# A change to a kernel

A Trainium2 kernel in raw Bass. Each change is traced through the code before it is run; then its result is given, and at the end why.

## The inputs

The reference program's inputs, by name, type and shape:

~~~text
x: float32 [32, 128, 256]
ctx_1024: float32 [32, 128, 256]
L0_xattn_w_q: float32 [256, 256]
L0_xattn_b_q: float32 [256]
L0_xattn_w_k: float32 [256, 256]
L0_xattn_b_k: float32 [256]
L0_xattn_w_v: float32 [256, 256]
L0_xattn_b_v: float32 [256]
L0_xattn_w_o: float32 [256, 256]
L0_xattn_b_o: float32 [256]
L0_ffn_router: float32 [256, 8]
L0_ffn_experts_gate: float32 [8, 256, 128]
L0_ffn_experts_up: float32 [8, 256, 128]
L0_ffn_experts_down: float32 [8, 128, 256]
L0_ffn_shared_gate: float32 [256, 256]
L0_ffn_shared_up: float32 [256, 256]
L0_ffn_shared_down: float32 [256, 256]
L1_xattn_rel_emb: float32 [1024, 16]
L1_xattn_wq: float32 [256, 256]
L1_xattn_bq: float32 [256]
L1_xattn_wk: float32 [256, 256]
L1_xattn_bk: float32 [256]
L1_xattn_wv: float32 [256, 256]
L1_xattn_bv: float32 [256]
L1_xattn_wo: float32 [256, 256]
L1_xattn_bo: float32 [256]
L1_ffn_w1: float32 [1024, 256]
L1_ffn_conv_w: float32 [1024, 1, 3]
L1_ffn_conv_b: float32 [1024]
L1_ffn_w2: float32 [256, 1024]
~~~

## The kernel

This version passes the check below. Parts that the changes do not touch are left out, as marked.

~~~python
import math
from contextlib import ExitStack
import concourse.bass as bass
from concourse import mybir
from concourse.alu_op_type import AluOpType as ALU
F32 = mybir.dt.float32
BF16 = mybir.dt.bfloat16
F16 = mybir.dt.float16
ACT = mybir.ActivationFunctionType
X = mybir.AxisListType.X
P = 128
D = 256
C = D // P
# ... lines 14 to 18 left out
PARTS = 3
ROWS = 6 * DK
NE = 8
DE = 128
HID = 1024
HC = HID // P
HALF = HID // 2
ACT_SCALE = 2.0 ** 10
TAP_SCALE = 2.0 ** 13
# ... lines 28 to 47 left out
def lay_out(nc, ctx, net):
    def sb(name, shape, dt=F32):
        return ctx.enter_context(nc.sbuf_tensor(name, shape, dt))
    net.bank = [ctx.enter_context(nc.psum_tensor(f"bank{i}", [P, 512], F32)) for i in range(8)]
    nb = net.nb
    net.x = sb("x_all", [P, nb, D])
    net.moments = sb("moments_all", [P, nb, 2])
    net.var_eps = sb("var_eps_all", [P, nb, 1])
    net.rstd = sb("rstd_all", [P, nb, 1])
    net.minus_half = sb("minus_half", [P, nb, 1])
    net.wT = sb("wT", [P, 8, C, D])
    net.w1T = sb("w1T", [P, C, HID], BF16)
    net.w2T = sb("w2T", [P, HC, D], BF16)
    net.w_dequant = sb("w_dequant", [P, 2])
    net.conv_w = sb("conv_w", [P, C, 3, 2, HID], F16)
    net.conv_bias = sb("conv_bias", [P, HID], BF16)
    net.half_scale = sb("half_scale", [P, 1])
    net.half_scale_127 = sb("half_scale_127", [P, 1])
    net.rel = sb("rel", [P, 2 * P], BF16)
    net.bias_col = sb("bias_col", [P, C, 4])
    net.bias_row = sb("bias_row", [P, 4, D])
    net.prob_bias = sb("prob_bias", [P, 1])
    net.id_f = sb("id_f", [P, P])
    net.id_b = sb("id_b", [P, P], BF16)
    net.ones_b = sb("ones_b", [P, P], BF16)
    net.pick = sb("pick", [PARTS * H, H, P], BF16)
def prepare(nc, net, ins):
    with ExitStack() as ctx:
        def sb(name, shape, dt=F32):
            return ctx.enter_context(nc.sbuf_tensor(name, shape, dt))
        sem = Semaphores(nc, "w")
# ... lines 79 to 83 left out
        w_scale = sb("w_scale", [P, 2])
# ... lines 85 to 117 left out
        nb = net.nb
# ... lines 119 to 283 left out
def project(nc, net, layer, with_context, ins):
# ... lines 285 to 291 left out
    with ExitStack() as ctx:
        def sb(name, shape, dt=F32):
            return ctx.enter_context(nc.sbuf_tensor(f"{tag}_{name}", shape, dt))
        sem = Semaphores(nc, tag)
        normed = sb("normed", [P, 2, 2, D])
        ctx_in = sb("ctx_in", [P, 2, 2, D])
        xT = sb("xT", [P, 2, C, 2 * P])
        cT = sb("cT", [P, 2, C, 2 * P])
        parts = [sb(f"parts{j}", [P, 2, PARTS, C * 2 * P], BF16) for j in range(nj)]
# ... lines 301 to 307 left out
        xT_copied = sem("xT_copied")
# ... lines 309 to 323 left out
        bank_x, bank_c = net.bank[0], net.bank[1]
        bank_j = net.bank[2:2 + nj]
        bank_v = net.bank[5:7]
        with nc.Block() as block:
# ... lines 328 to 366 left out
            def _(v):
                def norm(p, u, first):
                    if not first:
                        v.wait_ge(xT_done, p - 1)
                    for s in range(2):
                        i = nc.vector.tensor_scalar(normed[:, u, s, :], at(net.x, 2 * p + s), at(net.moments[:, :, 0:1], 2 * p + s),
                                                    at(net.rstd, 2 * p + s), ALU.subtract, ALU.mult)
                    i.then_inc(normed_ready, 1)
# ... lines 375 to 477 left out
            def _(pe):
                def turn(p, u, first, loads):
                    pe.wait_ge(normed_ready, p + 1)
                    if not first:
                        pe.wait_ge(xT_copied, p)
                    for c in range(C):
                        for s in range(2):
                            i = nc.tensor.transpose(bank_x[:, (c * 2 + s) * P:(c * 2 + s + 1) * P],
                                                    normed[:, u, s, c * P:(c + 1) * P], net.id_f[:, :])
                    i.then_inc(xT_done, 1)
                    if with_context:
                        if not first:
                            pe.wait_ge(cT_copied, p)
                        pe.wait_ge(ctx_loaded[u], 16 * loads)
                        for c in range(C):
                            for s in range(2):
                                i = nc.tensor.transpose(bank_c[:, (c * 2 + s) * P:(c * 2 + s + 1) * P],
                                                        ctx_in[:, u, s, c * P:(c + 1) * P], net.id_f[:, :])
                        i.then_inc(cT_done, 1)
# ... lines 497 to 542 left out
def ge(engine, semaphore, value):
    if not (isinstance(value, int) and value <= 0):
        engine.wait_ge(semaphore, value)
# ... lines 546 to 548 left out
        engine.nop(nofuse=True)
def attend(nc, net, layer):
    tag = f"a{layer}"
    nb = net.nb
    pos = layer == 1
    m_out = 4 * layer + 3
    with ExitStack() as ctx:
        def sb(name, shape, dt=F32):
            return ctx.enter_context(nc.sbuf_tensor(f"{tag}_{name}", shape, dt))
        sem = Semaphores(nc, tag)
# ... lines 559 to 597 left out
        out_done = sem("out_done")
        x_biased = sem("x_biased")
        x_added = sem("x_added")
# ... lines 601 to 625 left out
        with nc.Block() as block:
# ... lines 627 to 656 left out
            def active(k, u, t):
                static = isinstance(k, int)
                return (not static or k < nb, not static or 1 <= k <= nb, not static or k >= 2)
            @block.tensor
            def _(pe):
# ... lines 662 to 670 left out
                def turn(k, u, q):
                    pe.wait_ge(added, 4 * k + q + 1)
                    ge(pe, max_done, 4 * k + q)
                    for n in range(4):
                        i = nc.tensor.transpose(bank_turn[:, n * P:(n + 1) * P], s_T[:, u % 2, 4 * q + n, :], net.id_f[:, :])
                    i.then_inc(turned, 1)
# ... lines 677 to 728 left out
                def slot(k, u, t):
# ... lines 730 to 798 left out
                pipeline(pe, nb, slot)
            @block.scalar
            def _(act):
                def copy_positions(p, g, f):
# ... lines 803 to 805 left out
                    nc.scalar.activation(pos_T[:, g, f * fill:(f + 1) * fill, :].rearrange("p i n -> p (i n)"), bank_pos[:, :],
                                         ACT.Copy).then_inc(pos_copied, 1)
# ... lines 808 to 819 left out
                def low_waits_before(engine, m, q):
                    if not (isinstance(m, int) and m == 0):
                        low_waits(engine, m - 1, q)
                def slot(k, u, t):
                    do_s, do_e, do_o = active(k, u, t)
# ... lines 825 to 828 left out
                    if do_e:
                        act.wait_ge(rows_done, m + 1)
                        ge(act, shifted, 4 * m - 4)
                        nc.scalar.activation(neg_rows[:, (u - 1) % 2, :], rows_ps, ACT.Copy).then_inc(rows_copied, 1)
# ... lines 833 to 837 left out
                    if do_o:
                        act.wait_ge(attnT_done, n + 1)
                        ge(act, out_done, n)
                        nc.scalar.activation(attnT[:, :, :].rearrange("p c t -> p (c t)"), bank_misc[:, 0:D], ACT.Copy).then_inc(attnT_copied, 1)
# ... lines 842 to 854 left out
                pipeline(act, nb, slot)
            @block.gpsimd
            def _(pool):
                def negative_parts(k, u):
# ... lines 859 to 864 left out
                    nc.gpsimd.tensor_tensor(neg_rest[:, :], neg_max[:, b, :], a, ALU.subtract).then_inc(neg_step, 1)
# ... lines 866 to 868 left out
                    nc.gpsimd.tensor_tensor(c, neg_rest[:, :], bb, ALU.subtract).then_inc(neg_ready, 1)
                def slot(k, u, t):
                    do_s, do_e, do_o = active(k, u, t)
                    if do_o:
                        n = k - 2
                        ge(pool, x_added, n - 1)
                        nc.gpsimd.tensor_tensor(x_bias[:, u % 2, :], at(net.x, n), net.bias_row[:, 2 * layer + 1, :], ALU.add).then_inc(x_biased, 1)
                    for q in range(QUADS):
                        if do_s and q == (3 if pos else 2):
                            negative_parts(k, u)
                        if do_e and LOW[q] == "pool":
                            make_low(nc.gpsimd, pool, k - 1, u, q)
                pipeline(pool, nb, slot)
# ... lines 882 to 885 left out
            def _(v):
                def quad(ap, q):
                    return ap[:, 4 * q:4 * q + 4, :]
                def maximum(k, u, q):
# ... lines 890 to 893 left out
                    nc.vector.tensor_reduce(neg_max[:, u % 2, 4 * q:4 * q + 4], src, X, ALU.max, negate=True).then_inc(max_done, 1)
                def add_positions(k, u, q, pair):
# ... lines 896 to 899 left out
                    nc.vector.tensor_tensor(quad(s_T[:, u % 2, :, :], q), bank_s[q % 2][:, :].rearrange("p (h t) -> p h t", h=4),
                                            pos_T[:, u // 2, :, :].rearrange("p i (h b) -> p b h i", b=2)[:, u % 2, 4 * q:4 * q + 4, :],
                                            ALU.add).then_inc(added, 1)
                def add_shift(m, u, q):
# ... lines 904 to 906 left out
                    nc.vector.tensor_tensor(z, bank_t[q % 2][:, :].rearrange("p (h t) -> p h t", h=4), z, ALU.add).then_inc(z_ready, 1)
                def normalise(n):
                    v.wait_ge(pv_done, n + 1)
                    out = bank_pv[:, 0:H * VW].rearrange("p (h w) -> p h w", w=VW)
                    nc.vector.reciprocal(sums[:, :], out[:, :, DK]).then_inc(recip, 1)
                    v.wait_ge(recip, n + 1)
                    ge(v, attnT_done, n)
                    nc.vector.tensor_tensor(attn[:, :].rearrange("p (h w) -> p h w", w=DK), out[:, :, 0:DK],
                                            sums[:, :].unsqueeze(2).to_broadcast([P, H, DK]), ALU.mult).then_inc(attn_ready, 1)
                def add_output(n, u):
                    v.wait_ge(out_done, n + 1)
                    v.wait_ge(x_biased, n + 1)
                    nc.vector.tensor_tensor(at(net.x, n), bank_misc[:, 0:D], x_bias[:, u % 2, :], ALU.add).then_inc(x_added, 1)
                def statistics(n):
                    apart(v, x_added, n + 1)
# ... lines 922 to 928 left out
                def slot(k, u, t):
                    do_s, do_e, do_o = active(k, u, t)
# ... lines 931 to 981 left out
                pipeline(v, nb, slot)
                v.wait_ge(stats_ready, nb)
                nc.vector.tensor_scalar(net.var_eps[:, :, 0], net.moments[:, :, 1], LN_EPS, None, ALU.add).then_inc(var_ready, 1)
                v.wait_ge(var_ready, 1)
        sem.release()
def experts(nc, net, ins):
    nb = net.nb
    with ExitStack() as ctx:
        def sb(name, shape, dt=F32):
            return ctx.enter_context(nc.sbuf_tensor(f"m_{name}", shape, dt))
        sem = Semaphores(nc, "m")
        NC = NE + C
# ... lines 994 to 1003 stand in the diff
        tap_scale = sb("tap_scale", [P, 2])
        tap_step = sb("tap_step", [P, 3])
        taps_high = sb("taps_high", [P, HID, 3], F16)
        taps_low = sb("taps_low", [P, HID, 3], F16)
        bias_all = sb("bias_all", [P, HID])
        bias_parts = sb("bias_parts", [P, PARTS, HID], BF16)
        acts = sb("acts", [P, NC, P])
        actsT = sb("actsT", [P, NC, P])
        top = sb("top", [P, 8])
        neg_top = sb("neg_top", [P, 1])
        expd = sb("expd", [P, NE])
        exp_sum = sb("exp_sum", [P, 1])
        recip = sb("recip", [P, 1])
        prob = sb("prob", [P, 16])
        best = sb("best", [P, 8])
        left = sb("left", [P, 16])
        coef = sb("coef", [P, 2, NE])
        stats = sb("stats", [P, 6])
        agg = sb("agg", [P, 2])
        loaded = sem("loaded")
        filled = sem("filled")
        normed_ready = sem("normed_ready")
        taps_loaded = sem("taps_loaded")
        tap_scaled = sem("tap_scaled")
# ... lines 1028 to 1033 stand in the diff
        unit_done = sem("unit_done")
        tanh_ready = sem("tanh_ready")
        gated_ready = sem("gated_ready")
# ... lines 1037 to 1043 stand in the diff
        var_ready = sem("var_ready")
        final = sem("final")
        bank_x = net.bank[0]
        logits = bank_x[:, D:D + NE]
        bank_g = [net.bank[1], net.bank[3], net.bank[1]]
        bank_u = [net.bank[2], net.bank[4], net.bank[1]]
# ... lines 1050 to 1063 stand in the diff
                sp.dma_start(router[:, :, :], ins["L0_ffn_router"].rearrange("(c p) e -> p c e", p=P)).then_inc(loaded, 16)
                for c in range(C):
                    s = slice(c * P, (c + 1) * P)
                    sp.dma_start(gate[:, c, :, :], ins["L0_ffn_experts_gate"][:, s, :].rearrange("e p d -> p e d")).then_inc(loaded, 16)
                    sp.dma_start(up[:, c, :, :], ins["L0_ffn_experts_up"][:, s, :].rearrange("e p d -> p e d")).then_inc(loaded, 16)
                    sp.dma_start(shared[:, c, 0, :], ins["L0_ffn_shared_gate"][s, :]).then_inc(loaded, 16)
                    sp.dma_start(shared[:, c, 1, :], ins["L0_ffn_shared_up"][s, :]).then_inc(loaded, 16)
                    sp.dma_start(down[:, NE + c, :], ins["L0_ffn_shared_down"][s, :]).then_inc(loaded, 16)
                sp.dma_start(down[:, 0:NE, :], ins["L0_ffn_experts_down"].rearrange("e p d -> p e d")).then_inc(loaded, 16)
                sp.dma_start(taps[:, :, :].rearrange("p c k -> p (c k)"),
                             ins["L1_ffn_conv_w"].rearrange("c o k -> (c o k)").partition_broadcast(P)).then_inc(taps_loaded, 16)
                sp.dma_start(bias_all[:, :], ins["L1_ffn_conv_b"].partition_broadcast(P)).then_inc(taps_loaded, 16)
                sp.wait_ge(loaded, 192)
                sp.wait_ge(taps_loaded, 32)
            @block.tensor
            def _(pe):
                def turn(k, u):
                    pe.wait_ge(normed_ready, k + 1)
                    ge(pe, exp_ready, k)
                    for c in range(C):
                        i = nc.tensor.transpose(bank_x[:, c * P:(c + 1) * P], normed[:, u, c * P:(c + 1) * P], net.id_f[:, :])
                    i.then_inc(xT_done, 1)
                def route_logits(k, u):
                    pe.wait_ge(xT_copied, k + 1)
# ... lines 1088 to 1133 stand in the diff
            def _(act):
# ... lines 1135 to 1162 stand in the diff
                def subtract(out, in0, in1):
                    nc.gpsimd.tensor_tensor(out, in0, in1, ALU.subtract).then_inc(tap_work, 1)
                pool.wait_ge(tap_scaled, 6)
                flat = taps[:, :, :].rearrange("p c k -> p (c k)")
                high = taps_high[:, :, :].rearrange("p c k -> p (c k)")
                nc.gpsimd.tensor_scalar(flat, flat, tap_scale[:, 0:1], None, ALU.mult).then_inc(tap_work, 1)
                nc.gpsimd.tensor_scalar(bias_all[:, :], bias_all[:, :], tap_scale[:, 1:2], None, ALU.mult).then_inc(tap_work, 1)
                pool.wait_ge(tap_work, 2)
                nc.gpsimd.tensor_copy(high, flat).then_inc(tap_work, 1)
                nc.gpsimd.tensor_copy(bias_parts[:, 0, :], bias_all[:, :]).then_inc(tap_work, 1)
                pool.wait_ge(tap_work, 4)
                subtract(taps_low[:, :, :].rearrange("p c k -> p (c k)"), flat, high)
                subtract(bias_all[:, :], bias_all[:, :], bias_parts[:, 0, :])
# ... lines 1176 to 1178 left out
                subtract(bias_parts[:, 2, :], bias_all[:, :], bias_parts[:, 1, :])
# ... lines 1180 to 1184 left out
                for part, values in enumerate((taps_high, taps_low)):
                    for c in range(C):
                        for tap in range(3):
                            nc.gpsimd.tensor_tensor(net.conv_w[:, c, tap, part, :], net.w1T[:, c, :], values[:, :, tap], ALU.mult).then_inc(tap_work, 1)
# ... lines 1189 to 1193 left out
            def _(v):
                def norm(k, u):
                    ge(v, xT_done, k - 1)
                    nc.vector.tensor_scalar(normed[:, u, :], at(net.x, k), at(net.moments[:, :, 0:1], k), at(net.rstd, k),
                                            ALU.subtract, ALU.mult).then_inc(normed_ready, 1)
                def route_begin(k):
                    v.wait_ge(logits_done, k + 1)
                    nc.vector.tensor_copy(left[:, 8:16], logits).then_inc(route, 1)
                    v.wait_ge(route, 9 * k + 1)
                    nc.vector.tensor_reduce(neg_top[:, :], left[:, 8:16], X, ALU.max, negate=True).then_inc(route, 1)
                def route_end(k, u):
                    v.wait_ge(exp_ready, k + 1)
                    nc.vector.reciprocal(recip[:, :], exp_sum[:, :]).then_inc(route, 1)
                    v.wait_ge(route, 9 * k + 3)
                    nc.vector.tensor_scalar(prob[:, 0:NE], expd[:, :], recip[:, :], None, ALU.mult).then_inc(route, 1)
                    apart(v, route, 9 * k + 4)
                    nc.vector.max(top[:, :], prob[:, 0:NE]).then_inc(route, 1)
                    v.wait_ge(route, 9 * k + 5)
                    nc.vector.tensor_copy(best[:, 0:2], top[:, 0:2]).then_inc(route, 1)
                    apart(v, route, 9 * k + 6)
                    nc.vector.match_replace(left[:, :], best[:, :], prob[:, :], 0.0).then_inc(route, 1)
# ... lines 1215 to 1247 stand in the diff
                    apart(v, ln, 2 * k + 1)
# ... lines 1249 to 1254 stand in the diff
                                            apply_absolute_value=True).then_inc(tap_scaled, 1)
                    v.wait_ge(tap_scaled, 1)
                    nc.vector.tensor_scalar(tap_step[:, 1:2], tap_step[:, 0:1], 1e-6, 1.0 / TAP_SCALE, ALU.max, ALU.mult).then_inc(tap_scaled, 1)
                    v.wait_ge(tap_scaled, 2)
                    nc.vector.reciprocal(tap_scale[:, 0:1], tap_step[:, 1:2]).then_inc(tap_scaled, 1)
                    nc.vector.tensor_scalar(tap_step[:, 2:3], tap_step[:, 1:2], net.w_dequant[:, 0:1], 1.0 / ACT_SCALE, ALU.mult, ALU.mult).then_inc(tap_scaled, 1)
                    v.wait_ge(tap_scaled, 4)
                    nc.vector.reciprocal(tap_scale[:, 1:2], tap_step[:, 2:3]).then_inc(tap_scaled, 1)
                    nc.vector.tensor_scalar(net.half_scale[:, :], tap_step[:, 2:3], 0.5, None, ALU.mult).then_inc(tap_scaled, 1)
                    v.wait_ge(tap_scaled, 6)
                nc.vector.memset(prob[:, :], -5.0).then_inc(filled, 1)
# ... lines 1266 to 1274 stand in the diff
                v.wait_ge(var_ready, 1)
        sem.release()
def bitnet(nc, net, out):
    nb = net.nb
    with ExitStack() as ctx:
        def sb(name, shape, dt=F32):
            return ctx.enter_context(nc.sbuf_tensor(f"f_{name}", shape, dt))
        sem = Semaphores(nc, "f")
        id_h = sb("id_h", [P, P], F16)
        normed = sb("normed", [P, D])
# ... lines 1285 to 1290 left out
        deq_parts = sb("deq_parts", [P, 2, 2, D], F16)
        deqT = sb("deqT", [P, 2, C, 2, P + 2], F16)
        tanh = sb("tanh", [P, 2, HALF])
# ... lines 1294 to 1311 left out
        tanh_ready = sem("tanh_ready")
# ... lines 1313 to 1318 left out
        out_done = sem("out_done")
        result_ready = sem("result_ready")
        stored = [sem(f"stored{i}") for i in range(2)]
        bank_y = (net.bank[0:2], net.bank[2:4])
        bank_t = net.bank[4]
        deqT_ps = bank_t[:, 0:2 * P].bitcast(F16)
        bank_q2 = net.bank[5]
        bank_o = net.bank[6]
        def steps(engine, slot):
            for k in range(4):
                slot(k, k % 2, k // 2)
            with engine.Fori(2, nb // 2 - 1) as t:
                for u in range(2):
                    slot(2 * t + u, u, t)
            for k in range(nb - 2, nb + 1):
                slot(k, k % 2, k // 2)
        def active(k):
            static = isinstance(k, int)
            return not static or k < nb - 1, not static or k < nb, not static or k >= 1
        with nc.Block() as block:
            @block.sync
            def _(sp):
                def slot(k, u, t):
                    if active(k)[2]:
                        n, b = k - 1, 1 - u
                        sp.wait_ge(result_ready, n + 1)
                        sp.dma_start(out[bass.ds(n, 1)].rearrange("n p d -> p (n d)"), result[:, b, :]).then_inc(stored[b], 16)
                steps(sp, slot)
                for b in range(2):
                    sp.wait_ge(stored[b], 16 * (nb // 2))
            @block.gpsimd
            def _(pool):
                def lower(k, u):
                    pool.wait_ge(high_ready, k + 1)
                    ge(pool, deqT_done, k - 1)
                    nc.gpsimd.tensor_tensor(deq_parts[:, u, 1, :], deq[:, :], deq_parts[:, u, 0, :], ALU.subtract).then_inc(low_ready, 1)
                def slot(k, u, t):
                    if active(k)[0]:
                        lower(k + 1, 1 - u)
                lower(0, 0)
                steps(pool, slot)
            @block.tensor
            def _(pe):
                def turn(k, u):
                    pe.wait_ge(low_ready, k + 1)
                    ge(pe, deqT_copied, k)
                    for c in range(C):
                        for part in range(2):
                            i = nc.tensor.transpose(deqT_ps[:, (c * 2 + part) * P:(c * 2 + part + 1) * P],
                                                    deq_parts[:, u, part, c * P:(c + 1) * P], id_h[:, :])
                    i.then_inc(deqT_done, 1)
                def product(k, u, half, first):
                    bank = bank_y[u][half][:, :]
                    ch = slice(half * HALF, (half + 1) * HALF)
                    if first:
                        pe.wait_ge(deqT_copied, k + 1)
                        ge(pe, silu_ready, 2 * k + half - 3)
                        nc.tensor.matmul(bank, net.ones_b[:, :], net.conv_bias[:, ch], start=True, stop=False)
                    terms = [(tap, c, a, w) for tap in range(3) for c in range(C) for a, w in ((0, 0), (0, 1), (1, 0))]
                    for n, (tap, c, a, w) in list(enumerate(terms))[0 if first else 9:9 if first else 18]:
                        i = nc.tensor.matmul(bank, deqT[:, u, c, a, tap:tap + P], net.conv_w[:, c, tap, w, ch],
# ... lines 1380 to 1382 left out
                def slot(k, u, t):
                    before, product_too, end = active(k)
# ... lines 1385 to 1389 left out
                    if end:
# ... lines 1391 to 1397 left out
                    if before:
                        turn(k + 1, 1 - u)
                    if end:
                        pe.wait_ge(q2T_copied, n + 1)
                        ge(pe, result_ready, n)
                        for c in range(HC):
                            i = nc.tensor.matmul(bank_o[:, 0:D], q2T[:, c, :], net.w2T[:, c, :], start=(c == 0), stop=(c == HC - 1))
                        i.then_inc(out_done, 1)
                pe.wait_ge(init, 4)
                turn(0, 0)
                steps(pe, slot)
            @block.scalar
            def _(act):
                def upper(k, u):
                    act.wait_ge(quant1, 8 * k + 8)
                    ge(act, deqT_done, k - 1)
                    nc.scalar.activation(deq_parts[:, u, 0, :], deq[:, :], ACT.Copy).then_inc(high_ready, 1)
                def copy_turned(k, u):
                    act.wait_ge(deqT_done, k + 1)
                    ge(act, conv_done, 2 * k - 2)
                    nc.scalar.activation(deqT[:, u, :, :, 1:P + 1], deqT_ps.rearrange("p (c n t) -> p c n t", c=C, n=2),
                                         ACT.Copy).then_inc(deqT_copied, 1)
                def tangent(k, u, half):
                    act.wait_ge(conv_done, 2 * k + half + 1)
                    ge(act, silu_ready, 2 * k + half - 1)
                    nc.scalar.activation(tanh[:, half, :], bank_y[u][half][:, :], ACT.Tanh, scale=net.half_scale[:, :]).then_inc(tanh_ready, 1)
                def slot(k, u, t):
                    before, product_too, end = active(k)
                    n = k - 1
                    if end:
                        tangent(n, 1 - u, 1)
                        act.wait_ge(quant2, 7 * n + 7)
                        ge(act, q2_ready, n)
                        nc.scalar.activation(round2[:, :], silu2[:, :], ACT.Copy, bias=ROUND, scale=scale2[:, :]).then_inc(rounded, 1)
                    if product_too:
                        tangent(k, u, 0)
                    if before:
                        upper(k + 1, 1 - u)
                    if end:
                        act.wait_ge(q2T_done, n + 1)
                        ge(act, out_done, n)
                        nc.scalar.activation(q2T[:, :, :].rearrange("p c t -> p (c t)"), bank_q2[:, :].bitcast(BF16), ACT.Copy).then_inc(q2T_copied, 1)
                    if before:
                        copy_turned(k + 1, 1 - u)
# ... lines 1442 to 1444 left out
                steps(act, slot)
            @block.vector
            def _(v):
                def quantise(k):
                    nc.vector.tensor_scalar(normed[:, :], at(net.x, k), at(net.moments[:, :, 0:1], k), at(net.rstd, k),
                                            ALU.subtract, ALU.mult).then_inc(quant1, 1)
                    v.wait_ge(quant1, 8 * k + 1)
                    nc.vector.tensor_reduce(big1[:, :], normed[:, :], X, ALU.max, apply_absolute_value=True).then_inc(quant1, 1)
                    v.wait_ge(quant1, 8 * k + 2)
                    nc.vector.tensor_scalar(inv1[:, 0:1], big1[:, :], 1e-5, 1.0 / 127.0, ALU.max, ALU.mult).then_inc(quant1, 1)
                    v.wait_ge(quant1, 8 * k + 3)
                    nc.vector.reciprocal(scale1[:, :], inv1[:, 0:1]).then_inc(quant1, 1)
                    nc.vector.tensor_scalar(inv1[:, 1:2], inv1[:, 0:1], ACT_SCALE, None, ALU.mult).then_inc(quant1, 1)
                def quantise_end(k):
                    v.wait_ge(quant1, 8 * k + 5)
                    nc.vector.tensor_scalar(round1[:, :], normed[:, :], scale1[:, :], ROUND, ALU.mult, ALU.add).then_inc(quant1, 1)
                    v.wait_ge(quant1, 8 * k + 6)
                    nc.vector.tensor_scalar(q1[:, :], round1[:, :], -ROUND, 127.0, ALU.add, ALU.min).then_inc(quant1, 1)
                    v.wait_ge(quant1, 8 * k + 7)
                    ge(v, low_ready, k)
                    nc.vector.tensor_scalar(deq[:, :], q1[:, :], inv1[:, 1:2], None, ALU.mult).then_inc(quant1, 1)
                def silu(k, u, half):
                    s = slice(half * HALF, (half + 1) * HALF)
                    v.wait_ge(tanh_ready, 2 * k + half + 1)
                    ge(v, rounded, k)
                    nc.vector.scalar_tensor_tensor(out=silu2[:, s], in0=tanh[:, half, :], scalar=1.0, in1=bank_y[u][half][:, :],
                                                   op0=ALU.add, op1=ALU.mult).then_inc(silu_ready, 1)
                    v.wait_ge(silu_ready, 2 * k + half + 1)
                    ge(v, quant2, 7 * k)
                    nc.vector.tensor_reduce(big2[:, half:half + 1], silu2[:, s], X, ALU.max, apply_absolute_value=True).then_inc(quant2, 1)
                def slot(k, u, t):
                    before, product_too, end = active(k)
                    n, b = k - 1, 1 - u
                    if end:
# ... lines 1479 to 1482 left out
                        nc.vector.tensor_scalar(step2[:, :], big2_all[:, :], net.half_scale_127[:, :], 1e-5 / 127.0, ALU.mult, ALU.max).then_inc(quant2, 1)
# ... lines 1484 to 1512 left out
    net = Net()
    net.nb = ins["x"].shape[0]
    pairs = net.nb // 2
    net.q_scr = [nc.dram_tensor(f"q_scratch{n}", (pairs, PARTS, P, C * 2 * P), BF16, kind="Internal").ap() for n in range(2)]
    net.k_scr = [nc.dram_tensor(f"k_scratch{n}", (pairs, PARTS, P, C * 2 * P), BF16, kind="Internal").ap() for n in range(2)]
    net.v_scr = [nc.dram_tensor(f"v_scratch{n}", (pairs, P, 2 * H * PARTS * VW), BF16, kind="Internal").ap() for n in range(2)]
# ... lines 1519 to 1542 left out
~~~

## The check

Each version is built for the chip and then run in the instruction-level simulator with its race detector on. The run must end, and the outputs must be finite and agree with the reference within bounds. A version can fail by a data race, a semaphore race, a deadlock, NaN or inf, wrong values, a read of memory that it has not written, or a refusal by the build. The simulator fills memory that was never written with NaN and refuses most reads of bytes that still belong to an earlier tile.

## Change 1, to the kernel above

~~~diff
--- before.py
+++ after.py
@@ -994,10 +994,19 @@
         gate = sb("gate", [P, C, NE, DE])
         up = sb("up", [P, C, NE, DE])
         shared = sb("shared", [P, C, 2, D])
+        gate_parts = sb("gate_parts", [P, C, 2, NE, DE], F16)
+        up_parts = sb("up_parts", [P, C, 2, NE, DE], F16)
+        shared_parts = sb("shared_parts", [P, C, 2, 2, D], F16)
+        largest = sb("largest", [P, 4])
+        largest_row = sb("largest_row", [1, 1])
+        ones_row = sb("ones_row", [1, P])
+        w_scale = sb("w_scale", [P, 1])
+        w_step = sb("w_step", [P, 5])
         down = sb("down", [P, NC, D])
         router = sb("router", [P, C, NE])
         normed = sb("normed", [P, 2, D])
         xT = sb("xT", [P, 2, C, P])
+        x_parts = sb("x_parts", [P, 2, 2, C, P], F16)
         tanh = sb("tanh", [P, 3, 512])
         gated = sb("gated", [P, 3, 512])
         taps = sb("taps", [P, HID, 3])
@@ -1028,6 +1037,13 @@
         tap_work = sem("tap_work")
         xT_done = sem("xT_done")
         xT_copied = sem("xT_copied")
+        x_high = sem("x_high")
+        x_low = sem("x_low")
+        scaling = sem("scaling")
+        largest_turned = sem("largest_turned")
+        largest_spread = sem("largest_spread")
+        w_high = sem("w_high")
+        w_low = sem("w_low")
         logits_done = sem("logits_done")
         route = sem("route")
         exp_ready = sem("exp_ready")
@@ -1037,7 +1053,7 @@
         acts_ready = sem("acts_ready")
         actsT_done = sem("actsT_done")
         actsT_copied = sem("actsT_copied")
-        out_done = sem("out_done")
+        down_done = sem("down_done")
         x_added = sem("x_added")
         ln = sem("ln")
         stats_ready = sem("stats_ready")
@@ -1050,14 +1066,20 @@
         bank_a = net.bank[5:7]
         bank_o = net.bank[7]
         UNITS = ((0, 4), (4, 8), (8, 10))
+        PIECES = [(w[:, c, lo:hi, :], w_parts[:, c, :, lo:hi, :]) for lo, hi in UNITS[:2]
+                  for w, w_parts in ((gate, gate_parts), (up, up_parts)) for c in range(C)]
+        PIECES += [(shared[:, c, :, :], shared_parts[:, c, :, :, :]) for c in range(C)]
         def steps(engine, slot):
-            for u in range(2):
-                slot(u, u)
+            for k in range(2):
+                slot(k, k % 2)
             with engine.Fori(1, nb // 2 - 1) as t:
                 for u in range(2):
                     slot(2 * t + u, u)
-            for u in range(2):
-                slot(nb - 2 + u, u)
+            for k in range(nb - 2, nb + 1):
+                slot(k, k % 2)
+        def active(k):
+            static = isinstance(k, int)
+            return not static or k < nb, not static or k >= 1, not static or k < nb - 1
         with nc.Block() as block:
             @block.sync
             def _(sp):
@@ -1088,46 +1110,58 @@
                     for c in range(C):
                         i = nc.tensor.matmul(logits, xT[:, u, c, :], router[:, c, :], start=(c == 0), stop=(c == C - 1))
                     i.then_inc(logits_done, 1)
+                def unit(k, u, n):
+                    lo, hi = UNITS[n]
+                    ge(pe, acts_ready, (3 * k, 3 * k - 1, 3 * k + 1)[n])
+                    for w, bank in (((gate_parts, bank_g[n]), (up_parts, bank_u[n])) if n < 2 else ((shared_parts, bank_g[n]),)):
+                        terms = [(c, a, b) for c in range(C) for a, b in ((0, 0), (0, 1), (1, 0))]
+                        for m, (c, a, b) in enumerate(terms):
+                            rhs = w[:, c, b, lo:hi, :] if n < 2 else w[:, c, b, :, :]
+                            i = nc.tensor.matmul(bank[:, :], x_parts[:, u, a, c, :], rhs.rearrange("p e d -> p (e d)"),
+                                                 start=(m == 0), stop=(m == len(terms) - 1))
+                    i.then_inc(unit_done, 1)
+                def turn_acts(k, n):
+                    lo, hi = UNITS[n]
+                    pe.wait_ge(acts_ready, 3 * k + n + 1)
+                    ge(pe, actsT_copied, 3 * k + n - (0 if n == 0 else 1))
+                    for e in range(lo, hi):
+                        i = nc.tensor.transpose(bank_a[n % 2][:, (e - lo) * P:(e - lo + 1) * P], acts[:, e, :], net.id_f[:, :])
+                    i.then_inc(actsT_done, 1)
+                def sum_down(k, n):
+                    lo, hi = UNITS[n]
+                    pe.wait_ge(actsT_copied, 3 * k + n + 1)
+                    if n == 0:
+                        ge(pe, x_added, k)
+                    for e in range(lo, hi):
+                        i = nc.tensor.matmul(bank_o[:, 0:D], actsT[:, e, :], down[:, e, :], start=(e == 0), stop=(e == NC - 1))
+                    i.then_inc(down_done, 1)
                 def slot(k, u):
-                    for n, (lo, hi) in enumerate(UNITS):
-                        if n == 2:
-                            pe.wait_ge(acts_ready, 3 * k + 1)
-                            if not (isinstance(k, int) and k == nb - 1):
-                                turn(k + 1, 1 - u)
-                        elif n == 0:
-                            ge(pe, acts_ready, 3 * k)
-                        else:
-                            ge(pe, acts_ready, 3 * k - 1)
-                        for w, bank in (((gate, bank_g[n]), (up, bank_u[n])) if n < 2 else ((shared, bank_g[n]),)):
-                            for c in range(C):
-                                rhs = w[:, c, lo:hi, :] if n < 2 else w[:, c, :, :]
-                                i = nc.tensor.matmul(bank[:, :], xT[:, u, c, :], rhs.rearrange("p e d -> p (e d)"),
-                                                     start=(c == 0), stop=(c == C - 1))
-                        i.then_inc(unit_done, 1)
-                    if not (isinstance(k, int) and k == nb - 1):
-                        route_logits(k + 1, 1 - u)
-                    def turn_acts(n):
-                        lo, hi = UNITS[n]
-                        pe.wait_ge(acts_ready, 3 * k + n + 1)
-                        ge(pe, actsT_copied, 3 * k + n - 1)
-                        for e in range(lo, hi):
-                            i = nc.tensor.transpose(bank_a[n % 2][:, (e - lo) * P:(e - lo + 1) * P], acts[:, e, :], net.id_f[:, :])
-                        i.then_inc(actsT_done, 1)
-                    def sum_down(n):
-                        lo, hi = UNITS[n]
-                        pe.wait_ge(actsT_copied, 3 * k + n + 1)
-                        for e in range(lo, hi):
-                            i = nc.tensor.matmul(bank_o[:, 0:D], actsT[:, e, :], down[:, e, :], start=(e == 0), stop=(e == NC - 1))
-                        return i
-                    turn_acts(0)
-                    turn_acts(1)
-                    ge(pe, x_added, k)
-                    sum_down(0)
-                    turn_acts(2)
-                    sum_down(1)
-                    sum_down(2).then_inc(out_done, 1)
+                    units, end, after = active(k)
+                    if units:
+                        pe.wait_ge(x_low, k + 1)
+                        if isinstance(k, int) and k == 0:
+                            pe.wait_ge(w_low, len(PIECES))
+                        unit(k, u, 0)
+                    if end:
+                        turn_acts(k - 1, 2)
+                        sum_down(k - 1, 1)
+                        sum_down(k - 1, 2)
+                    if units:
+                        unit(k, u, 1)
+                        turn_acts(k, 0)
+                        unit(k, u, 2)
+                        if after:
+                            turn(k + 1, 1 - u)
+                        sum_down(k, 0)
+                        turn_acts(k, 1)
+                        if after:
+                            route_logits(k + 1, 1 - u)
+                pe.wait_ge(scaling, 5)
+                nc.tensor.transpose(bank_o[0:1, 0:P], largest[:, 3:4], net.id_f[:, :]).then_inc(largest_turned, 1)
+                pe.wait_ge(scaling, 6)
+                nc.tensor.matmul(bank_o[:, 0:1], ones_row[:, :], largest_row[:, :], start=True, stop=True).then_inc(largest_spread, 1)
+                turn(0, 0)
                 pe.wait_ge(loaded, 192)
-                turn(0, 0)
                 route_logits(0, 0)
                 steps(pe, slot)
             @block.scalar
@@ -1135,28 +1169,44 @@
                 def copy_x(k, u):
                     act.wait_ge(xT_done, k + 1)
                     ge(act, unit_done, 3 * k - 3)
+                    nc.scalar.activation(x_parts[:, u, 0, :, :].rearrange("p c t -> p (c t)"), bank_x[:, 0:D], ACT.Copy,
+                                         scale=ACT_SCALE).then_inc(x_high, 1)
                     nc.scalar.activation(xT[:, u, :, :].rearrange("p c t -> p (c t)"), bank_x[:, 0:D], ACT.Copy).then_inc(xT_copied, 1)
                 def route_exp(k):
                     act.wait_ge(route, 9 * k + 2)
                     nc.scalar.activation(expd[:, :], logits, ACT.Exp, bias=neg_top[:, :], accum_out=exp_sum[:, :]).then_inc(exp_ready, 1)
+                def tangent(k, n):
+                    act.wait_ge(unit_done, 3 * k + n + 1)
+                    ge(act, gated_ready, 3 * k + n - 2)
+                    w = 512 if n < 2 else D
+                    nc.scalar.activation(tanh[:, n, 0:w], bank_g[n][:, 0:w], ACT.Tanh, scale=w_step[:, 3:4]).then_inc(tanh_ready, 1)
+                def copy_acts(k, n):
+                    lo, hi = UNITS[n]
+                    act.wait_ge(actsT_done, 3 * k + n + 1)
+                    ge(act, down_done, 3 * k + n - 2)
+                    nc.scalar.activation(actsT[:, lo:hi, :].rearrange("p e t -> p (e t)"), bank_a[n % 2][:, 0:(hi - lo) * P],
+                                         ACT.Copy).then_inc(actsT_copied, 1)
                 def slot(k, u):
-                    last = isinstance(k, int) and k == nb - 1
-                    for n in range(3):
-                        act.wait_ge(unit_done, 3 * k + n + 1)
-                        ge(act, gated_ready, 3 * k + n - 2)
-                        w = 512 if n < 2 else D
-                        nc.scalar.activation(tanh[:, n, 0:w], bank_g[n][:, 0:w], ACT.Tanh, scale=0.5).then_inc(tanh_ready, 1)
-                        if n == 1 and not last:
+                    units, end, after = active(k)
+                    if units:
+                        tangent(k, 0)
+                    if end:
+                        copy_acts(k - 1, 2)
+                    if units:
+                        tangent(k, 1)
+                        copy_acts(k, 0)
+                        tangent(k, 2)
+                        if after:
                             copy_x(k + 1, 1 - u)
-                    if not last:
-                        route_exp(k + 1)
-                    for n, (lo, hi) in enumerate(UNITS):
-                        act.wait_ge(actsT_done, 3 * k + n + 1)
-                        ge(act, out_done, k)
-                        nc.scalar.activation(actsT[:, lo:hi, :].rearrange("p e t -> p (e t)"), bank_a[n % 2][:, 0:(hi - lo) * P],
-                                             ACT.Copy).then_inc(actsT_copied, 1)
+                        copy_acts(k, 1)
+                        if after:
+                            route_exp(k + 1)
                 copy_x(0, 0)
+                act.wait_ge(scaling, 8)
+                for w, parts in PIECES:
+                    nc.scalar.activation(parts[:, 0, :, :], w, ACT.Copy, scale=w_scale[:, :]).then_inc(w_high, 1)
                 route_exp(0)
+                act.wait_ge(scaling, 11)
                 steps(act, slot)
             @block.gpsimd
             def _(pool):
@@ -1215,33 +1265,32 @@
                     v.wait_ge(route, 9 * k + 7)
                     nc.vector.tensor_tensor(left[:, 0:NE], prob[:, 0:NE], left[:, 0:NE], ALU.subtract).then_inc(route, 1)
                     v.wait_ge(route, 9 * k + 8)
-                    nc.vector.tensor_scalar(coef[:, u, :], left[:, 0:NE], 0.5, None, ALU.mult).then_inc(route, 1)
-                def slot(k, u):
-                    last = isinstance(k, int) and k == nb - 1
-                    if not last:
-                        norm(k + 1, 1 - u)
-                    v.wait_ge(route, 9 * k + 9)
-                    for n, (lo, hi) in enumerate(UNITS):
-                        w = 512 if n < 2 else D
-                        v.wait_ge(tanh_ready, 3 * k + n + 1)
-                        nc.vector.scalar_tensor_tensor(out=gated[:, n, 0:w], in0=tanh[:, n, 0:w], scalar=1.0, in1=bank_g[n][:, 0:w],
-                                                       op0=ALU.add, op1=ALU.mult).then_inc(gated_ready, 1)
-                        v.wait_ge(gated_ready, 3 * k + n + 1)
-                        ge(v, actsT_done, 3 * k)
-                        if n < 2:
-                            for e in range(lo, hi):
-                                i = nc.vector.scalar_tensor_tensor(
-                                    out=acts[:, e, :], in0=gated[:, n, (e - lo) * DE:(e - lo + 1) * DE], scalar=coef[:, u, e:e + 1],
-                                    in1=bank_u[n][:, (e - lo) * DE:(e - lo + 1) * DE], op0=ALU.mult, op1=ALU.mult)
-                        else:
+                    nc.vector.tensor_scalar(coef[:, u, :], left[:, 0:NE], w_step[:, 4:5], None, ALU.mult).then_inc(route, 1)
+                def lower_x(k, u):
+                    v.wait_ge(x_high, k + 1)
+                    nc.vector.scalar_tensor_tensor(out=x_parts[:, u, 1, :, :].rearrange("p c t -> p (c t)"), in0=bank_x[:, 0:D], scalar=ACT_SCALE,
+                                                   in1=x_parts[:, u, 0, :, :].rearrange("p c t -> p (c t)"),
+                                                   op0=ALU.mult, op1=ALU.subtract).then_inc(x_low, 1)
+                def unit(k, u, n):
+                    lo, hi = UNITS[n]
+                    w = 512 if n < 2 else D
+                    v.wait_ge(tanh_ready, 3 * k + n + 1)
+                    nc.vector.scalar_tensor_tensor(out=gated[:, n, 0:w], in0=tanh[:, n, 0:w], scalar=1.0, in1=bank_g[n][:, 0:w],
+                                                   op0=ALU.add, op1=ALU.mult).then_inc(gated_ready, 1)
+                    v.wait_ge(gated_ready, 3 * k + n + 1)
+                    ge(v, actsT_done, 3 * k + n - 2)
+                    if n < 2:
+                        for e in range(lo, hi):
                             i = nc.vector.scalar_tensor_tensor(
-                                out=acts[:, NE:NC, :].rearrange("p e d -> p (e d)"), in0=gated[:, n, 0:D], scalar=0.5,
-                                in1=bank_u[n][:, D:2 * D], op0=ALU.mult, op1=ALU.mult)
-                        i.then_inc(acts_ready, 1)
-                    if not last:
-                        route_begin(k + 1)
-                        route_end(k + 1, 1 - u)
-                    v.wait_ge(out_done, k + 1)
+                                out=acts[:, e, :], in0=gated[:, n, (e - lo) * DE:(e - lo + 1) * DE], scalar=coef[:, u, e:e + 1],
+                                in1=bank_u[n][:, (e - lo) * DE:(e - lo + 1) * DE], op0=ALU.mult, op1=ALU.mult)
+                    else:
+                        i = nc.vector.scalar_tensor_tensor(
+                            out=acts[:, NE:NC, :].rearrange("p e d -> p (e d)"), in0=gated[:, n, 0:D], scalar=w_step[:, 4:5],
+                            in1=bank_u[n][:, D:2 * D], op0=ALU.mult, op1=ALU.mult)
+                    i.then_inc(acts_ready, 1)
+                def finish(k):
+                    v.wait_ge(down_done, 3 * k + 3)
                     nc.vector.tensor_tensor(at(net.x, k), bank_o[:, 0:D], at(net.x, k), ALU.add).then_inc(x_added, 1)
                     apart(v, x_added, k + 1)
                     nc.vector.bn_stats(stats[:, :], at(net.x, k)).then_inc(ln, 1)
@@ -1249,6 +1298,45 @@
                     nc.vector.bn_aggr(agg[:, :], stats[:, :]).then_inc(ln, 1)
                     apart(v, ln, 2 * k + 2)
                     nc.vector.tensor_copy(at(net.moments, k), agg[:, :]).then_inc(stats_ready, 1)
+                def slot(k, u):
+                    units, end, after = active(k)
+                    if after:
+                        norm(k + 1, 1 - u)
+                    if units:
+                        v.wait_ge(route, 9 * k + 9)
+                        unit(k, u, 0)
+                    if end:
+                        finish(k - 1)
+                    if units:
+                        unit(k, u, 1)
+                        unit(k, u, 2)
+                    if after:
+                        lower_x(k + 1, 1 - u)
+                        route_begin(k + 1)
+                        route_end(k + 1, 1 - u)
+                def scale_weights():
+                    nc.vector.memset(ones_row[:, :], 1.0).then_inc(scaling, 1)
+                    v.wait_ge(loaded, 192)
+                    for n, w in enumerate((gate, up, shared)):
+                        nc.vector.tensor_reduce(largest[:, n:n + 1], w[:, :, :, :].rearrange("p c e d -> p (c e d)"), X, ALU.max,
+                                                apply_absolute_value=True).then_inc(scaling, 1)
+                    v.wait_ge(scaling, 4)
+                    nc.vector.tensor_reduce(largest[:, 3:4], largest[:, 0:3], X, ALU.max).then_inc(scaling, 1)
+                    v.wait_ge(largest_turned, 1)
+                    nc.vector.tensor_reduce(largest_row[:, :], bank_o[0:1, 0:P], X, ALU.max).then_inc(scaling, 1)
+                    v.wait_ge(largest_spread, 1)
+                    nc.vector.tensor_scalar(w_step[:, 0:1], bank_o[:, 0:1], 1e-6, 1.0 / TAP_SCALE, ALU.max, ALU.mult).then_inc(scaling, 1)
+                    v.wait_ge(scaling, 7)
+                    nc.vector.reciprocal(w_scale[:, :], w_step[:, 0:1]).then_inc(scaling, 1)
+                    nc.vector.tensor_scalar(w_step[:, 1:2], w_step[:, 0:1], 1.0 / ACT_SCALE, None, ALU.mult).then_inc(scaling, 1)
+                    v.wait_ge(scaling, 9)
+                    nc.vector.tensor_scalar(w_step[:, 3:4], w_step[:, 1:2], 0.5, None, ALU.mult).then_inc(scaling, 1)
+                    nc.vector.tensor_scalar(w_step[:, 4:5], w_step[:, 1:2], w_step[:, 1:2], 0.5, ALU.mult, ALU.mult).then_inc(scaling, 1)
+                    v.wait_ge(scaling, 11)
+                    for n, (w, parts) in enumerate(PIECES):
+                        v.wait_ge(w_high, n + 1)
+                        nc.vector.scalar_tensor_tensor(out=parts[:, 1, :, :], in0=w, scalar=w_scale[:, :], in1=parts[:, 0, :, :],
+                                                       op0=ALU.mult, op1=ALU.subtract).then_inc(w_low, 1)
                 def scale_taps():
                     v.wait_ge(taps_loaded, 32)
                     nc.vector.tensor_reduce(tap_step[:, 0:1], taps[:, :, :].rearrange("p c k -> p (c k)"), X, ALU.max,
@@ -1266,9 +1354,11 @@
                 nc.vector.memset(best[:, :], -5.0).then_inc(filled, 1)
                 v.wait_ge(filled, 2)
                 norm(0, 0)
-                scale_taps()
+                scale_weights()
+                lower_x(0, 0)
                 route_begin(0)
                 route_end(0, 0)
+                scale_taps()
                 steps(v, slot)
                 v.wait_ge(stats_ready, nb)
                 nc.vector.tensor_scalar(net.var_eps[:, :, 0], net.moments[:, :, 1], LN_EPS, None, ALU.add).then_inc(var_ready, 1)
~~~

### Trace

1. Hunks in order.
- 994: new SBUF tensors `gate_parts`, `up_parts`, `shared_parts`, `x_parts` (F16), `largest`, `largest_row`, `ones_row`, `w_scale`, `w_step`.
- 1028, 1037: semaphores `x_high`, `x_low`, `scaling`, `largest_turned`, `largest_spread`, `w_high`, `w_low`; `out_done` becomes `down_done`.
- 1050: `PIECES` (10 entries); `steps` gains slot k = nb; `active`.
- 1088 (PE): `unit` on F16 parts; slot reordered; prologue uses `bank_o`; `turn(0, 0)` moved before `loaded`.
- 1135 (ACT): `copy_x` also writes `x_parts[:, u, 0]` from `bank_x`; `tangent`, `copy_acts`; weight high parts.
- 1215, 1249, 1266 (DVE): `lower_x` reads `bank_x[:, 0:D]`; `unit`, `finish`, `scale_weights`; `scale_taps` moved later.

2. Space per partition. New: 8192 + 8192 + 4096 + 2048 + about 600 bytes, near 23 KiB. `lay_out` holds about 61 KiB besides `x_all`, which takes nb KiB. The old `experts` tensors hold about 99 KiB (gate 8, up 8, shared 4, down 10, normed 2, xT 2, tanh 6, gated 6, taps 12, taps_high/low 12, bias 10, acts/actsT 10, small ones; summed 90 plus the small ones, so about 91). The total is about 175 KiB + nb KiB, with nb = 32 about 207 KiB, close to the limit of about 208 KiB.

3. Prologue `scaling`, all increments from DVE: memset 1, three reduces 2 to 4, `largest[:, 3:4]` 5, `largest_row` 6, `w_step[:, 0:1]` 7, `w_scale` 8, `w_step[:, 1:2]` 9, then 10 and 11. PE waits for 5, transposes into `bank_o[0:1, 0:P]`; DVE reads after `largest_turned`. PE waits for 6, which covers `ones_row` and that read, then writes `bank_o[:, 0:1]`. ACT waits for 8 before using `w_scale` and 11 before `w_step[:, 3:4]`. DVE waits 11 itself before `w_step[:, 4:5]`. `w_step[:, 2:3]` is unwritten and unread. `w_high` gets 10 increments without needing DVE past 8, `w_low` gets 10, PE waits `len(PIECES)` = 10. `turn(0, 0)` needs only `normed_ready`, raised before `scale_weights`. No cycle.

4. Shapes: `PIECES` gives `parts` as [P, 2, 4, DE] or [P, 2, 2, D], so `parts[:, 0]` matches `w`. `rhs` is 512 contiguous F16 columns, one bank of output. Each new DVE instruction has at most one PSUM tensor input. Scales: gate bank = x·2^10 · w/step; `w_step[:, 1:2]` = step/2^10 undoes it, tanh scale is half of it, and the product of two banks takes 0.5·that². Scaled weights reach 8192; scaled x is at most about 16·1024. Both fit F16.

5. Is `bank_x` read by two engines at once? ACT's `copy_x(k)` issues two reads of `bank_x[:, 0:D]`: the first ends in `.then_inc(x_high, 1)`, the second, `nc.scalar.activation(xT[:, u, :, :]..., bank_x[:, 0:D], ACT.Copy).then_inc(xT_copied, 1)`, follows with no wait. DVE's `lower_x(k)` begins `v.wait_ge(x_high, k + 1)` and reads `in0=bank_x[:, 0:D]` on all 128 partitions. It has no wait on `xT_copied`.
For k = 0: ACT runs `copy_x(0, 0)` first, then the `PIECES` copies that raise `w_high`. DVE waits `w_high` ≥ 10 before `lower_x(0, 0)`, so with ACT's FIFO queue this trip comes after the `xT` copy.
For k = 1, in slot 0: ACT runs `tangent(0, 2)`, then `copy_x(1, 1)`. DVE runs `unit(0, 0, 2)`, which waits `tanh_ready` ≥ 3 (raised before `copy_x`), then `lower_x(1, 1)` waits `x_high` ≥ 2. The last ACT event known to DVE is the first activation. The second, a read of bank 0, is ordered with `lower_x` by nothing, and starts just as `x_high` releases DVE. The Trainium skill, "PSUM — Partial Sum Buffer", states that two engines on one bank and quadrant at once raise a collision error, a ScalarE read against a VectorE read included. This is a bank conflict, repeated for every k from 1 to nb − 1.

6. Can PE write `bank_x` while `lower_x` reads it? `route_logits(k + 1)` writes `logits = bank_x[:, D:D + NE]`, the same bank, after `pe.wait_ge(xT_copied, k + 1)` for its own k, with no wait on `x_low`. In slot 0 PE first runs `turn_acts(0, 1)`, waiting `acts_ready` ≥ 2, which is DVE's `unit(0, 0, 1)`. DVE's `unit(0, 0, 2)` and `lower_x(1, 1)` come later. So the logits matmuls and `lower_x(1, 1)` are unordered, on different columns of bank 0; the same page says disjoint columns of one bank and quadrant still collide. In the prologue, `route_logits(0, 0)` waits only `loaded` and `xT_copied` ≥ 1, so it is unordered with `lower_x(0, 0)` too, though likely far earlier in time. A second conflict, and the earliest in program order.

7. `turn(k + 1)` overwriting `bank_x[:, 0:D]`: PE waited `x_low` ≥ k + 1 at the head of slot k, closing `lower_x(k)`; `xT_copied` ≥ k + 1 was waited in `route_logits(k)`; `ge(pe, exp_ready, k + 1)` covers `route_exp(k)`. Closed by those three waits.

8. `bank_a`: `turn_acts(k, 0)` waits `actsT_copied` ≥ 3k, covering `copy_acts(k − 1, 2)` on the shared bank 5. `turn_acts(k, 2)` waits ≥ 3k + 1, covering `copy_acts(k, 0)`. `turn_acts(k, 1)` waits ≥ 3k, past bank 6's last read at 3k − 1. Sound.

9. `actsT` and `bank_o`: `copy_acts(1, 0)` waits `down_done` ≥ 1, `sum_down(0, 0)`, the reader of those rows. `finish(k)` waits 3k + 3; `sum_down(k, 0)` waits `x_added` ≥ k. For k = 0, the prologue read of `bank_o[:, 0:1]` precedes `w_low` ≥ 10. The group from e = 0 to 9 spans slots, with no other writer of bank 7 between.

10. Deadlock, slot 1. PE: `unit(1, 0)` needs `acts_ready` ≥ 3, given in DVE slot 0. `turn_acts(0, 2)` lets ACT's `copy_acts(0, 2)` run (`down_done` ≥ 0 skipped), then `sum_down(0, 2)` brings `down_done` to 3 and frees `finish(0)`. `unit(1, 2)` needs `acts_ready` ≥ 4, DVE `unit(1, 0)`, which needs `actsT_done` ≥ 1. `sum_down(1, 0)` needs `x_added` ≥ 1 from `finish(0)`. Slot nb runs only the `end` branch and brings `stats_ready` to nb. `scale_taps` later only delays Pool, which waits `tap_scaled` ≥ 6. No cycle.

11. `x_parts[:, u, 0]` rewrite: `ge(act, unit_done, 3 * k - 3)` covers the units of k − 2; `lower_x` follows `x_high`, which inherits that wait.

12. Weighing. Counts, scales and SBUF reuse close. Bank 0 is left open: `lower_x` is unordered with the logits matmul from k = 0, and with ACT's `xT` copy from k = 1, where the two reads are released at nearly the same moment. A lack of space would be met earlier but cannot be shown. The forecast is a PSUM bank conflict on `bank_x`.

Verdict before the run: it fails with a data race (chance of passing: 17 in 100).

### Result

The version failed with a data race.

~~~text
PsumBankConflict: PSUM bank conflict (core 0): DVE READ(bank0) and the earlier PE WRITE(bank0) both use PSUM bank 0, partitions 0-31, and nothing orders them: the earlier instruction is PE instruction #4779 and engine DVE is only synchronized with PE instructions through #4777.
Prior Instruction I-4564 :  PE Matmult out=[dt.float32@bank0_set+256:[[512, 128], [1, 8]]] in=[dt.float32@m_router_set+8:[[16, 128], [1, 8]], dt.float32@m_xT_set+128:[[512, 128], [1, 128]]] start_tensor_calc=False stop_tensor_calc=True tile_size=(128, 128) tile_position=(0, 0)  update:S[m_logits_done]++1
Current Instruction I-5315 : DVE TensorScalarPtr wait:S[m_x_high]>=1 out=[dt.float16@m_x_parts_set+256:[[1024, 128], [1, 256]]] in=[dt.float32@bank0_set:[[512, 128], [1, 256]], 1024, dt.float16@m_x_parts_set:[[1024, 128], [1, 256]]] op0=AluOpType.mult reverse0=False op1=AluOpType.subtract reverse1=False apply_transpose=False is_tensor_scalar_addr=False is_scalar_tensor_tensor=True is_tensor_tensor_scan=False negate_second_output=False  update:S[m_x_low]++1
~~~

## Trying a fix

Step 6 found it: DVE I-5315, waiting `m_x_high` >= 1, is `lower_x(0, 0)`; PE #4779, I-4564, is the second logits matmul, while DVE knows PE through #4777. `x_low` must order PE; step 5's ScalarE overlap on bank 0 also needs `xT_copied` before `lower_x`.

~~~diff
--- before.py
+++ after.py
@@ -1108,4 +1108,5 @@
                 def route_logits(k, u):
                     pe.wait_ge(xT_copied, k + 1)
+                    pe.wait_ge(x_low, k + 1)
                     for c in range(C):
                         i = nc.tensor.matmul(logits, xT[:, u, c, :], router[:, c, :], start=(c == 0), stop=(c == C - 1))
@@ -1269,4 +1270,5 @@
                 def lower_x(k, u):
                     v.wait_ge(x_high, k + 1)
+                    v.wait_ge(xT_copied, k + 1)
                     nc.vector.scalar_tensor_tensor(out=x_parts[:, u, 1, :, :].rearrange("p c t -> p (c t)"), in0=bank_x[:, 0:D], scalar=ACT_SCALE,
                                                    in1=x_parts[:, u, 0, :, :].rearrange("p c t -> p (c t)"),
~~~

Bank 0 now passes from both ScalarE copies to `lower_x`, then to the logits matmuls. The new waits add no cycle: `lower_x(k + 1)` needs `copy_x(k + 1)`, which follows `turn(k + 1)`, issued on PE before `route_logits(k + 1)`; in the prologue PE serves both `bank_o` steps first. Counts stay unchanged and each semaphore keeps one incrementing engine. The remaining risk is a fault hidden behind this one, such as the numerical bounds. Chance of passing: 87 in 100.

The patched version passed the check.

The run confirms that the patched version passes; it was not run on a chip. The patch cures the fault: `x_low` puts `lower_x` ahead of the logits matmuls, and `xT_copied` puts it behind ACT's second read. No run tested either wait alone, so the need for the second rests on the code. The logits matmuls give up their freedom to run beside `lower_x`, which bank 0 never allowed.

## Why change 1 failed

The Trainium skill, "PSUM — Partial Sum Buffer", decides it: two engines may not use one bank and quadrant at once, even on disjoint columns. Before the change, `xT_copied` covered ACT, the only printed reader of `bank_x[:, 0:D]`, and DVE reached bank 0 only behind `logits_done`.

By that page a chip is harmed too, with status 1004 and mostly wrong data in the read where the accesses overlap in time (not run).

The trace in hindsight. Step 6 decided it, prologue pair included. Step 5's ACT and DVE conflict follows from the code, but the failing run stopped before it.

Step 2 is false in "about 99 KiB": its own list sums to 90 KiB, and the same bracket corrects the figure to "about 91", which the total then uses. Its "about 61 KiB" for `lay_out` rested on the unprinted H. Apart from the tensors sized by nb, the printed shapes give 56884 bytes, about 55.6 KiB, plus `pick`.

The space doubt of steps 2 and 12 is settled: the failing version was built and reached the simulator, and the patched version, which adds no tensor, passed.

To carry over. When a change gives a PSUM bank a new read or write, list every access by another engine to the same bank and 32-partition quadrants, other columns and prologue calls included, and find the wait, the chain of waits or the all-engine barrier that orders each against the new access. A writer's existing wait for an old reader need not cover a new one.
